# A change to a kernel

A Trainium2 kernel in raw Bass. Each change is traced through the code before it is run; then its result is given, and at the end why.

## The inputs

The reference program's inputs, by name, type and shape:

~~~text
x: float32 [8, 512, 256]
ctx_1024: float32 [8, 64, 256]
mask_BxS2_bf1: bool [8, 64]
mask_Bx1x1xS2_ff1: float32 [8, 1, 1, 64]
mask_SxS2_ik1: int32 [512, 64]
g_xattn: float32 [4]
g_ffn: float32 [4]
L0_xattn_Wq: float32 [256, 256]
L0_xattn_bq: float32 [256]
L0_xattn_Wkv: float32 [256, 512]
L0_xattn_bkv: float32 [512]
L0_xattn_Wo: float32 [256, 256]
L0_xattn_bo: float32 [256]
L0_ffn_gamma_light: float32 [256]
L0_ffn_wq_light: float32 [256, 512]
L0_ffn_wkv_light: float32 [256, 1024]
L0_ffn_wo_light: float32 [512, 256]
L0_ffn_q_routing_token: float32 [256]
L0_ffn_kv_routing_token: float32 [256]
L0_ffn_gamma_heavy: float32 [256]
L0_ffn_wq_heavy: float32 [256, 512]
L0_ffn_wkv_heavy: float32 [1024, 256]
L0_ffn_wo_heavy: float32 [512, 256]
L1_xattn_Wq: float32 [256, 256]
L1_xattn_bq: float32 [256]
L1_xattn_Wk: float32 [256, 256]
L1_xattn_bk: float32 [256]
L1_xattn_Wv: float32 [256, 256]
L1_xattn_bv: float32 [256]
L1_xattn_Wo: float32 [256, 256]
L1_xattn_bo: float32 [256]
L1_ffn_ln_gamma: float32 [256]
L1_ffn_ln_beta: float32 [256]
L1_ffn_fc1_q: int32 [256, 1024]
L1_ffn_fc1_scales: float32 [2, 1024]
L1_ffn_fc1_bias: float32 [1024]
L1_ffn_fc2_q: int32 [1024, 256]
L1_ffn_fc2_scales: float32 [8, 256]
L1_ffn_fc2_bias: float32 [256]
L2_xattn_Wq: float32 [256, 256]
L2_xattn_bq: float32 [256]
L2_xattn_Wk: float32 [256, 256]
L2_xattn_bk: float32 [256]
L2_xattn_Wv: float32 [256, 256]
L2_xattn_bv: float32 [256]
L2_ffn_wf: float32 [256, 256]
L2_ffn_uf: float32 [256, 256]
L2_ffn_bf: float32 [256]
L2_ffn_wi: float32 [256, 256]
L2_ffn_ui: float32 [256, 256]
L2_ffn_bi: float32 [256]
L2_ffn_wc: float32 [256, 256]
L2_ffn_uc: float32 [256, 256]
L2_ffn_bc: float32 [256]
L2_ffn_wo: float32 [256, 256]
L2_ffn_uo: float32 [256, 256]
L2_ffn_bo: float32 [256]
L2_ffn_in_c: float32 [256]
L3_xattn_w_q: float32 [256, 256]
L3_xattn_b_q: float32 [256]
L3_xattn_w_k: float32 [256, 256]
L3_xattn_b_k: float32 [256]
L3_xattn_w_v: float32 [256, 256]
L3_xattn_b_v: float32 [256]
L3_xattn_w_o: float32 [256, 256]
L3_xattn_b_o: float32 [256]
L3_ffn_gate_w: float32 [8, 256]
L3_ffn_rms_w: float32 [256]
L3_ffn_W1: float32 [8, 704, 256]
L3_ffn_W2: float32 [8, 704, 256]
L3_ffn_W3: float32 [8, 256, 704]
~~~

## The kernel

This version passes the check below. Parts that the changes do not touch are left out, as marked.

~~~python
from contextlib import ExitStack
from math import exp
import concourse.bass as bass
from concourse import mybir
import numpy as np
F32 = mybir.dt.float32
BF16 = mybir.dt.bfloat16
I32 = mybir.dt.int32
U8 = mybir.dt.uint8
ALU = mybir.AluOpType
ACT = mybir.ActivationFunctionType
AX_X = mybir.AxisListType.X
P = 128
B, S, D = 8, 512, 256
TB = S // P
NT = B * TB
KD = D // P
SC = 64
NH, HD = 16, 16
HH = NH // KD
NP = HH // 2
G = 4
GR = P // G
VW = HD + 1
LN_EPS = 1e-5
STAGES = ["L0_xattn", "L0_ffn", "L1_xattn", "L1_ffn", "L2_xattn", "L2_ffn", "L3_xattn", "L3_ffn"]
NE, DE = 8, 704
KE = -(-DE // P)
HE = DE // 2
MOE_TILES = 2 * B * S // P + NE - 1
E_N = 2 * KD * DE + KE * D
MOE_N = 3400
def shape_constants():
# ... lines 34 to 37 left out
    half = np.arange(2)
    for name, scale in (("of_head8", 64 ** -0.5), ("of_head4", 0.25)):
# ... lines 40 to 65 left out
def constant_columns():
    at, cols = 0, {}
# ... lines 68 to 73 left out
CONST_AT, CONST_N = constant_columns()
W_N, A_N = 9216, 17100
# ... lines 76 to 85 left out
        self.tensor, self.at, self.end = tensor, first, end
    def take(self, *shape):
        n = 1
        for s in shape:
            n *= s
        ap = self.tensor[:, self.at:self.at + n]
        self.at += n
        assert self.at <= self.end, (self.at, self.end)
        if len(shape) == 2:
            ap = ap.rearrange("p (a b) -> p a b", b=shape[1])
        elif len(shape) == 3:
            ap = ap.rearrange("p (a b c) -> p a b c", b=shape[1], c=shape[2])
        elif len(shape) == 4:
            ap = ap.rearrange("p (a b c d) -> p a b c d", b=shape[1], c=shape[2], d=shape[3])
        return ap
class Order:
    def __init__(self, eng, sem):
        self.eng, self.sem, self.base, self.k, self.i, self.per = eng, sem, 0, 0, None, 0
    def mark(self, ins):
        ins.then_inc(self.sem, 1)
        self.k += 1
    def turn(self, i, per):
        self.base, self.i, self.per, self.k = self.base + self.k, i, per, 0
# ... lines 109 to 111 left out
    def settle(self, back=0):
        v = self.base + self.k - back
        self.eng.wait_ge(self.sem, v if self.i is None else self.i * self.per + v)
class Names:
    pass
def flamingo_kernel(nc, T, out, stages):
    ctx = ExitStack()
    with ctx:
# ... lines 120 to 130 left out
            def take(name):
                if len(taken) < len(held):
                    num = held[len(taken)].num
                    nc.release_semaphore(held[len(taken)])
                    held[len(taken)] = nc.alloc_semaphore(name=name, num=num)
                else:
                    held.append(nc.alloc_semaphore(name=name))
                taken.append(held[len(taken)].num)
                numbers[k % 2] = taken
                return held[len(taken) - 1]
            return take
        x_all = sb("x_all", [P, NT + TB, D])
        consts = sb("consts", [P, CONST_N])
        ctx2T = sb("ctx2T", [P, KD, B, 2 * SC])
        tg = sb("tg", [P, 8])
        minus_half = sb("minus_half", [P, TB])
# ... lines 147 to 149 left out
        xnT = sb("xnT", [P, KD, S])
        stats = sb("stats", [P, TB, 6])
        mean_var = sb("mean_var", [P, TB, 2])
        var_eps = sb("var_eps", [P, TB])
        rstd = sb("rstd", [P, TB])
        moe_small = sb("moe_small", [P, MOE_N])
        PS = ctx.enter_context(nc.psum_tensor("PS", [P, 8, 512], F32))
        def const(name, rows=P):
            at, n = CONST_AT[name]
            return consts[0:rows, at:at + n]
        ident = const("ident")
# ... lines 161 to 167 left out
        x_updated = sem("x_updated")
        zeros_ready = sem("zeros_ready")
        sems_cleared = sem("sems_cleared")
        spare = sem("spare")
# ... lines 172 to 176 left out
        for k, name in enumerate(stages):
# ... lines 178 to 182 left out
            half = STAGES.index(name) % 2
# ... lines 184 to 204 left out
        def dve_layernorm(dve, order, s, i, last_read=None):
            for t in range(TB):
                order.mark(dve.bn_stats(stats[:, t, :], x_all[:, i * TB + t, :]))
            order.settle()
            dve.sem_inc(spare, 1)
            for t in range(TB):
                order.mark(dve.bn_aggr(mean_var[:, t, :], stats[:, t, :]))
            order.settle()
            dve.tensor_scalar(var_eps[:], mean_var[:, :, 1], LN_EPS, None, ALU.add).then_inc(s.var_ready, 1)
            dve.wait_ge(s.rstd_ready, i + 1)
            dve.wait_ge(s.xnT_psum, KD * i)
            if last_read is not None:
                dve.wait_ge(*last_read)
            for t in range(TB):
                dve.tensor_scalar(xn[:, t, :], x_all[:, i * TB + t, :], mean_var[:, t, 0:1], rstd[:, t:t + 1],
                                  ALU.subtract, ALU.mult).then_inc(s.ln_ready, 1)
# ... lines 221 to 235 left out
        LN_MARKS = 2 * TB
# ... lines 237 to 246 left out
        def pool_rstd(pool, s, i):
            pool.wait_ge(s.var_ready, i + 1)
            nc.gpsimd.tensor_tensor(rstd[:], var_eps[:], minus_half[:], ALU.pow).then_inc(s.rstd_ready, 1)
        def pe_transpose_xn(pe, s, i, banks=(0, 1), src=None, ready=None):
            src = xn if src is None else src
            for k in range(KD):
                for t in range(TB):
                    if k == 0:
                        pe.wait_ge(ready or s.ln_ready, TB * i + t + 1)
                    last = nc.tensor.transpose(PS[:, banks[k], t * P:(t + 1) * P], src[:, t, k * P:(k + 1) * P], ident)
                last.then_inc(s.xnT_psum, 1)
        def act_copy_xnT(act, s, i, banks=(0, 1)):
            for k in range(KD):
                act.wait_ge(s.xnT_psum, KD * i + k + 1)
                nc.scalar.activation(xnT[:, k, :], PS[:, banks[k], :], ACT.Copy).then_inc(s.xnT_ready, 1)
        env = Names()
        env.LN_MARKS, env.PS, env.act_copy_xnT, env.const = LN_MARKS, PS, act_copy_xnT, const
        env.ctx2T, env.dve_layernorm, env.ident, env.mean_var = ctx2T, dve_layernorm, ident, mean_var
        env.minus_half, env.nc, env.ones_bf = minus_half, nc, ones_bf
        env.pe_transpose_xn, env.pool_rstd, env.rstd, env.spare = pe_transpose_xn, pool_rstd, rstd, spare
        env.stage_start, env.stats, env.var_eps, env.x_all = stage_start, stats, var_eps, x_all
        env.x_updated, env.xn, env.xnT, env.zeros_ready = x_updated, xn, xnT, zeros_ready
        env.x_loaded = x_loaded
        env.pool_order, env.ln_stats, env.ln_variance, env.ln_apply = pool_order, ln_stats, ln_variance, ln_apply
        def load_x(sp, b):
            sp.dma_start(x_all[:, b * TB:(b + 1) * TB, :], T["x"][b].rearrange("(t p) d -> p t d", p=P)).then_inc(x_loaded[min(b, 2)], 16)
        def clear_sems(sp, k):
            for lo, hi in runs(clears[k]):
                last = sp.sem_clear(range(lo, hi))
            last.then_inc(sems_cleared, 1)
        env.clear_sems, env.sems_cleared = clear_sems, sems_cleared
        @block.sync
        def _(sp):
            for k, s in enumerate(plans):
                if k > 0:
                    sp.wait_ge(x_updated, NT * k)
                if k >= 2 and not s.handed:
                    clear_sems(sp, k)
                if s.name == "L1_xattn":
                    clear_sems(sp, k + 1)
                if k == 0:
                    for dst, src in s.first_loads:
                        sp.dma_start(dst, src).then_inc(s.keys_loaded, 16)
                    load_x(sp, 0)
                    for dst, src in s.loads:
                        sp.dma_start(dst, src).then_inc(s.weights_loaded, 16)
                    for b in range(1, B):
                        load_x(sp, b)
                for later in plans[k + 1:k + 2]:
                    for dst, src in later.first_loads:
                        sp.dma_start(dst, src).then_inc(later.keys_loaded, 16)
                    for dst, src in later.loads:
# ... lines 299 to 304 stand in the diff
                    if later.handed and later.front:
                        for entered in (s.xnT_psum, s.xnT_ready, s.ln_ready, s.rstd_ready):
                            sp.wait_ge(entered, 1)
                        clear_sems(sp, k + 1)
        @block.gpsimd
        def _(pool):
            nc.gpsimd.memset(minus_half[:], -0.5).then_inc(pool_order, 1)
            pool.wait_ge(pool_order, 1)
            order = Order(pool, pool_order)
            order.k = 1
            for s in plans:
                stage_start(pool, s)
                s.pool(pool, order, env, s)
        @block.scalar
        def _(act):
# ... lines 320 to 323 left out
            act.dma_start(tg[:, 0:4], T["g_xattn"].rearrange("(a n) -> a n", a=1).broadcast_to([P, 4])).then_inc(gates_loaded, 16)
            act.dma_start(tg[:, 4:8], T["g_ffn"].rearrange("(a n) -> a n", a=1).broadcast_to([P, 4])).then_inc(gates_loaded, 16)
            act.wait_ge(gates_loaded, 32)
            nc.scalar.activation(tg[:], tg[:], ACT.Tanh).then_inc(gates_ready, 1)
            for k in range(KD):
                act.wait_ge(ctx_psum, k + 1)
                src = PS[:, k, :].rearrange("p (b s) -> p b s", s=SC)
                for e in range(2):
                    nc.scalar.activation(ctx2T[:, k, :, e * SC:(e + 1) * SC], src, ACT.Copy).then_inc(ctx_ready, 1)
# ... lines 333 to 363 left out
    take = s.w.take
    s.wq, s.wk, s.wv, s.wo = take(KD, D), take(KD, D), take(KD, D), take(KD, D)
    s.bq, s.bk, s.bv, s.bo = take(KD), take(KD), take(D), take(D)
    s.of_head, s.minus_max, s.sums = take(2), take(KD, P), take(GR)
# ... lines 368 to 387 left out
    s.kT = take(KD, B * SC)
    s.vbd = take(B, D)
    s.max, s.maxT = take(S), take(S)
    take = s.a.take
# ... lines 392 to 394 left out
    s.mean_var, s.var_eps, s.rstd = take(NT, 2), take(NT), take(NT)
    s.probsT = take(KD, 4, S)
# ... lines 397 to 400 left out
        s.a.at = s.previous.back_end
    if s.masked:
        s.keep = take(B * SC)
# ... lines 404 to 408 left out
    s.handed = s.previous if L != "L0" else None
# ... lines 410 to 412 left out
    s.sems = {n: sem(f"{s.name}_{n}") for n in (
        "k_psum", "k_ready", "v_psum", "v_ready", "keys", "zeroed", "setup", "q_psum", "q_ready", "swap_psum", "swap_read", "q_roped",
        "scores", "max_ready", "maxT_psum", "maxT_ready", "shifted_psum", "exp_ready", "pv_psum",
        "den_psum", "recip_ready", "o_ready", "y_psum", "biased")}
# ... lines 417 to 424 left out
def wait_for(eng, sem, value):
    if not (isinstance(value, int) and value <= 0):
        eng.wait_ge(sem, value)
def all_turns(eng, turn, order=None, marks=0):
    turn(0, 0, first=True)
    with eng.Fori(0, (B - 2) // 2) as j:
        if order is not None:
            order.turn(j, 2 * marks)
        turn(2 * j + 1, 1)
        turn(2 * j + 2, 0)
    if order is not None:
        order.end((B - 2) // 2)
    turn(B - 1, 1, ahead=False)
    turn(B, 0, ahead=False, drain=True)
BANK_O, BANK_DEN, BANK_M = 4, 5, 6
def xattn_pe(pe, e, s):
    PS, nc = e.PS, e.nc
# ... lines 442 to 446 left out
        last.then_inc(s.sems["k_psum"], 1)
# ... lines 448 to 451 left out
        pe.wait_ge(s.sems["k_ready"], KD)
# ... lines 453 to 456 left out
        wait_for(pe, s.sems["v_ready"], 2 * (p - 1))
# ... lines 458 to 461 left out
        last.then_inc(s.sems["v_psum"], 1)
# ... lines 463 to 478 left out
    def scores(b, f):
# ... lines 480 to 483 left out
        wait_for(pe, s.sems["exp_ready"], 2 * (b - 1) + f)
# ... lines 485 to 496 left out
        last.then_inc(s.sems["scores"], 1)
# ... lines 498 to 500 left out
            pe.wait_ge(s.sems["v_ready"], B)
# ... lines 502 to 517 left out
    def values(b, f):
        if b == 0 and f == 0:
            pe.wait_ge(s.sems["v_ready"], B)
        pe.wait_ge(s.sems["exp_ready"], 2 * b + f + 1)
        wait_for(pe, s.sems["o_ready"], KD * b + f)
        for c in range(G):
            at = (G * f + c) * GR
# ... lines 525 to 544 left out
    if m:
        yT = routing_yT(e)
    def turn_y(b):
        pe.wait_ge(m.sems["y_ready"], TB * (b + 1))
# ... lines 549 to 569 left out
        nc.tensor.matmul(out, e.const("before"), m.picked[:, TB * NE:(2 * TB + 1) * NE], start=True, stop=False)
# ... lines 571 to 581 left out
        now, before, old, route, place = turn_of(s, n)
# ... lines 583 to 661 left out
    u.rows = T["unit_rows"].rearrange("(b t p) d -> b p t d", p=P, t=TB)
    c = Carver(small, 0, MOE_N)
    u.sum, u.minus_mean, u.ssq, u.rstd, u.n2 = (c.take(NT) for _ in range(5))
    u.rnorm, u.scale, u.norm, u.shift, u.raw, u.dots = (c.take(NT) for _ in range(6))
    u.first = c.at
    u.unit = c.take(2, TB, D)
    u.end = c.at + S
    u.sems = {n: sem(f"{s.name}_unit_{n}") for n in ("summed", "mean", "squared", "scaled", "ready", "product", "dot", "dots")}
# ... lines 670 to 680 left out
def unit_rows(act, e, u, b):
    act.wait_ge(u.sems["scaled"], b + 1)
    for t in range(TB):
        n = b * TB + t
        e.nc.scalar.activation(u.unit[:, b % 2, t, :], e.x_all[:, n, :], ACT.Identity, bias=u.shift[:, n:n + 1],
                             scale=u.scale[:, n:n + 1]).then_inc(u.sems["ready"], 1)
# ... lines 687 to 690 left out
        e.nc.scalar.activation(tile, tile, ACT.Copy, accum_out=u.raw[:, b * TB + t:b * TB + t + 1]).then_inc(u.sems["dot"], 1)
# ... lines 692 to 700 left out
def xattn_act(act, order, e, s):
    PS, nc = e.PS, e.nc
    handed = s.handed if s.front else None
# ... lines 704 to 707 left out
        act.wait_ge(s.sems["k_psum"], f + 1)
        nc.scalar.activation(s.kT[:, f, :], PS[:, s.k_bank + f, :], ACT.Identity, bias=s.bk[:, f:f + 1]).then_inc(s.sems["k_ready"], 1)
# ... lines 710 to 713 left out
    def query(b, f):
# ... lines 715 to 718 left out
        nc.scalar.activation(s.raw[:, f, :] if s.rope else s.qT[:, b % 3, f, :], PS[:, BANK_M + f, :], ACT.Identity,
                             bias=s.bq[:, f:f + 1]).then_inc(s.sems["q_ready"], 1)
    def exponentials(b, f):
        act.wait_ge(s.sems["shifted_psum"], 2 * b + f + 1)
        bias = dict(bias=s.bias_of_key[:, s.of_turn[b]:s.of_turn[b] + 1]) if s.masked else {}
        nc.scalar.activation(s.probsT[:, f, :, :], PS[:, 0:G, :], ACT.Exp, **bias).then_inc(s.sems["exp_ready"], 1)
# ... lines 725 to 729 left out
        yT = routing_yT(e)
# ... lines 731 to 756 left out
                                 bias=m.shift[:, b % 2, t:t + 1], scale=m.scale[:, b % 2, t:t + 1]).then_inc(m.sems["y_ready"], 1)
# ... lines 758 to 761 left out
                                 scale=m.res_scale[:, b % 2, t:t + 1]).then_inc(m.sems["residual"], 1)
        act.wait_ge(m.sems["residual"], TB * (b + 1))
# ... lines 764 to 804 left out
        now, before, old, route, place = turn_of(s, n)
# ... lines 806 to 840 left out
def xattn_dve(dve, order, e, s):
    PS = e.PS
    handed = s.handed if s.front else None
    def stats(b):
# ... lines 845 to 881 left out
    dve.wait_ge(s.sems["k_ready"], KD)
# ... lines 883 to 903 left out
    def place_values(p):
        dve.wait_ge(s.sems["v_psum"], p + 1)
        dve.wait_ge(s.sems["zeroed"], 2)
        src = PS[:, BANK_O + p % 2, :].rearrange("p (b j e d) -> p b j e d", b=2, e=2, d=HD)
        dst = s.vbd[:, 2 * p:2 * p + 2, :].rearrange("p b (j e d) -> p b j e d", e=2, d=HD)
        bv = s.bv.rearrange("p (o j e d) -> p o j e d", o=1, e=2, d=HD)
# ... lines 910 to 912 left out
                .then_inc(s.sems["v_ready"], 1)
# ... lines 914 to 925 left out
        dve.wait_ge(s.sems["scores"], 2 * b + f + 1)
# ... lines 927 to 1013 left out
    def norm_scales(b):
        par = b % 2
        dve.wait_ge(m.sems["norm_rstd"], b + 1)
        wait_for(dve, m.sems["residual"], TB * (b - 1))
# ... lines 1018 to 1031 left out
    dve.tensor_scalar(s.gbo, s.bo, s.gate, None, ALU.mult).then_inc(s.sems["setup"], 1)
# ... lines 1033 to 1038 left out
        now, before, old, route, place = turn_of(s, n)
        last = route and n >= B + 2
# ... lines 1041 to 1093 left out
def xattn_pool(pool, order, e, s):
# ... lines 1095 to 1105 left out
    handed = s.handed if m else None
# ... lines 1107 to 1120 left out
    pool.wait_ge(s.sems["setup"], 1)
# ... lines 1122 to 1131 left out
        wait_for(pool, m.sems["residual"], TB * (b - 1))
        nc.gpsimd.tensor_tensor(m.rstd[:, b % 2, :, :].rearrange("p c t -> p (c t)"), m.var.rearrange("p c t -> p (c t)"),
                                m.minus_half, ALU.pow).then_inc(m.sems["norm_rstd"], 1)
    def row_ends(b):
        y, par = m.y_rows[b % Y_BUFS], b % 2
        pool.wait_ge(m.sems["share_ready"], b + 1)
        pool.wait_ge(m.sems["y_ready"], TB * (b + 1))
# ... lines 1139 to 1169 left out
        nc.gpsimd.tensor_tensor(u.shift[:, c], u.minus_mean[:, c], u.scale[:, c], ALU.mult).then_inc(u.sems["scaled"], 1)
# ... lines 1171 to 1177 left out
                    .then_inc(c.sems["setup"], 1)
# ... lines 1179 to 1211 left out
    for n in range(s.turns):
        now, before, old, route, place = turn_of(s, n)
# ... lines 1214 to 1221 left out
        if place:
            if now:
                pool.wait_ge(s.sems["scores"], 2 * n + 2)
# ... lines 1225 to 1228 left out
FF = 1024
KF = FF // P
def plan_ffn1(s, T, sem, small):
    take = s.w.take
    s.w1, s.w2 = take(KD, FF), take(KF, D)
    s.sc1, s.sc2 = take(KD, FF), take(KF, D)
    s.b1, s.gamma, s.beta, s.b2 = take(KF), take(KD), take(KD), take(D)
    n = {c: T["L1_ffn_" + c] for c in ("q1", "q2", "sc1", "sc2", "b1", "gamma", "beta", "b2")}
    s.q1, s.q2 = s.w1.bitcast(I32), s.w2.bitcast(I32)
    s.loads += [(s.q1, n["q1"].rearrange("p (k n) -> p k n", k=KD)), (s.q2, n["q2"].rearrange("p (k n) -> p k n", k=KF)),
                (s.sc1.rearrange("p k n -> p (k n)"), n["sc1"].broadcast_to([P, KD * FF])),
                (s.sc2.rearrange("p k n -> p (k n)"), n["sc2"].broadcast_to([P, KF * D])),
                (s.b1, n["b1"]), (s.gamma, n["gamma"]), (s.beta, n["beta"]), (s.b2, n["b2"].broadcast_to([P, D]))]
    take = s.a.take
    s.yT = take(KF, S)
    s.a.at = s.previous.recip_end
    s.xng, s.hT = take(TB, D), take(KD, S)
# ... lines 1246 to 1291 stand in the diff
    if w == 0:
        dve.wait_ge(s.weights_loaded, 16 * len(s.loads))
        order.mark(dve.scalar_tensor_tensor(s.w1, s.q1, 128.0, s.sc1, ALU.subtract, ALU.mult))
        order.mark(dve.tensor_scalar(s.half_gate, s.gate, 0.5, None, ALU.mult))
    else:
        order.mark(dve.scalar_tensor_tensor(s.w2, s.q2, 128.0, s.sc2, ALU.subtract, ALU.mult))
        order.settle()
        dve.tensor_scalar(s.gb2, s.b2, s.half_gate, None, ALU.mult).then_inc(s.sems["setup"], 1)
def ffn1_first_norm(dve, order, e, s, i):
    dve.wait_ge(e.x_updated, s.x_before - NT + TB * (i + 1))
    for t in range(TB):
        order.mark(dve.bn_stats(e.stats[:, t, :], e.x_all[:, (B - 1 - i) * TB + t, :]))
    order.settle()
    for t in range(TB):
        order.mark(dve.bn_aggr(e.mean_var[:, t, :], e.stats[:, t, :]))
    order.settle()
    dve.tensor_scalar(e.var_eps[:], e.mean_var[:, :, 1], LN_EPS, None, ALU.add).then_inc(s.var_ready, 1)
def ffn1_second_norm(dve, order, e, s, i):
    dve.wait_ge(s.rstd_ready, i + 1)
    wait_for(dve, s.xnT_psum, KD * i)
    wait_for(dve, s.sems["residual"], 2 * i)
    for t in range(TB):
        dve.tensor_scalar(e.xn[:, t, :], e.x_all[:, (B - 1 - i) * TB + t, :], e.mean_var[:, t, 0:1], e.rstd[:, t:t + 1],
                          ALU.subtract, ALU.mult).then_inc(s.ln_ready, 1)
    dve.wait_ge(s.ln_ready, TB * (i + 1))
    for t in range(TB):
        order.mark(dve.bn_stats(e.stats[:, t, :], e.xn[:, t, :]))
    order.settle()
    for t in range(TB):
        order.mark(dve.bn_aggr(e.mean_var[:, t, :], e.stats[:, t, :]))
    order.settle()
    dve.tensor_scalar(e.var_eps[:], e.mean_var[:, :, 1], LN_EPS, None, ALU.add).then_inc(s.sems["var2_ready"], 1)
def ffn1_rows(dve, order, e, s, i):
    dve.wait_ge(s.sems["rstd2_ready"], i + 1)
    for t in range(TB):
        dve.tensor_scalar(s.hn[:, t, :], e.xn[:, t, :], e.mean_var[:, t, 0:1], e.rstd[:, t:t + 1],
# ... lines 1328 to 1347 stand in the diff
        pool.wait_ge(s.sems["var2_ready"], i + 1)
        nc.gpsimd.tensor_tensor(e.rstd[:], e.var_eps[:], e.minus_half[:], ALU.pow).then_inc(s.sems["rstd2_ready"], 1)
    front(0)
    gate = s.gate.rearrange("p (o d) -> p o d", o=1).broadcast_to([P, TB, D])
    bias = s.gb2.rearrange("p (o d) -> p o d", o=1).broadcast_to([P, TB, D])
    for i in range(B):
        tiles = e.x_all[:, (B - 1 - i) * TB:(B - i) * TB, :]
        pool.wait_ge(s.sems["hn_ready"], TB * (i + 1))
        nc.gpsimd.tensor_tensor(s.xng, e.xn[:], gate, ALU.mult).then_inc(s.sems["residual"], 1)
        pool.wait_ge(s.sems["residual"], 2 * i + 1)
# ... lines 1358 to 1363 stand in the diff
    take = s.w.take
    s.wq, s.wk, s.wv = take(KD, D), take(KD, D), take(KD, D)
    s.bq, s.bk, s.bv = take(KD), take(KD), take(D)
    s.mask = take(TB, SC)
    n = {c: T[f"{s.name}_{c}"] for c in ("wq", "wk", "wv", "bq", "bk", "bv")}
    for c, w in (("wq", s.wq), ("wk", s.wk), ("wv", s.wv)):
# ... lines 1370 to 1524 stand in the diff
        s.loads.append((s.wx[g], T[f"L2_ffn_w{n}"].rearrange("p (k n) -> p k n", k=KD)))
        s.loads.append((s.wc[g], T[f"L2_ffn_u{n}"].rearrange("p (k n) -> p k n", k=KD)))
        s.loads.append((s.bg[:, g, :], T[f"L2_ffn_b{n}"]))
    s.loads += [(s.wo, T["L2_ffn_wo"].rearrange("p (k n) -> p k n", k=KD)),
                (s.uo, T["L2_ffn_uo"].rearrange("p (k n) -> p k n", k=KD)),
                (s.bo, T["L2_ffn_bo"].broadcast_to([P, D])), (s.c0, T["L2_ffn_in_c"])]
    take = s.a.take
    s.cT = take(KD, S)
    s.gates = take(3, KD, S)
    s.a.at = s.a.end - (NT + TB) * D
    s.own = take(NT, D)
    s.last = take(TB, D)
    s.sems = {n: sem(f"{s.name}_{n}") for n in (
        "gate_psum", "gate_ready", "c_ready", "own_psum", "own_ready", "last_psum", "last_ready", "sum_ready", "pool_sum", "tanh_ready")}
    s.looks_ahead = True
    s.pe, s.act, s.dve, s.pool = ffn2_pe, ffn2_act, ffn2_dve, ffn2_pool
def ffn2_pe(pe, e, s):
    PS, nc = e.PS, e.nc
# ... lines 1543 to 1546 left out
    with pe.Fori(0, B) as i:
        pe.wait_ge(s.xnT_ready, KD * (i + 1))
# ... lines 1549 to 1574 left out
def ffn2_act(act, order, e, s):
    PS, nc = e.PS, e.nc
# ... lines 1577 to 1579 left out
    with act.Fori(0, B) as i:
        act.wait_ge(s.sems["c_ready"], i + 1)
        for g in range(3):
            for m in range(KD):
                act.wait_ge(s.sems["gate_psum"], NG * i + KD * g + m + 1)
                nc.scalar.activation(s.gates[:, g, m, :], PS[:, 2 + KD * g + m, :], ACT.Tanh if g == 2 else ACT.Sigmoid,
                                     bias=s.bg[:, g, m:m + 1]).then_inc(s.sems["gate_ready"], 1)
# ... lines 1587 to 1598 left out
        last = e.PS[:, 2:4, :].rearrange("p b (t d) -> p (b t) d", d=D)
# ... lines 1600 to 1616 left out
    PS = e.PS
# ... lines 1618 to 1644 left out
Y_BUFS = 3
# ... lines 1646 to 1649 left out
    m.hT = c.take(2, KE, P)
# ... lines 1651 to 1653 left out
    m.stats, m.mean_var = c.take(TB, 6), c.take(TB, 2)
    m.var, m.rstd, m.minus_half, m.minus_gate = c.take(2, TB), c.take(2, 2, TB), c.take(2 * TB), c.take(1)
    m.scale = m.rstd[:, :, 1, :]
# ... lines 1657 to 1662 left out
    m.pos, m.next, m.ahead = c.take(TB * NE), c.take(NE), c.take(NE)
# ... lines 1664 to 1670 left out
    m.sems = {n: sem(f"{s.name}_{n}") for n in (
        "norm_var", "norm_rstd", "norm_ready", "y_ready", "residual", "yT_psum", "yT_ready", "lr_psum", "lr_ready",
        "xn_shift", "diff_ready", "ratio_ready", "share_ready", "picked", "ranks_psum", "ranks_ready", "slots", "meta_ready")}
# ... lines 1674 to 1684 left out
def plan_moe(s, T, sem, small):
# ... lines 1686 to 1688 left out
    first = W_N - 2 * E_N
# ... lines 1690 to 1747 left out
def moe_pe(pe, e, s):
# ... lines 1749 to 1759 left out
    def widen(j):
# ... lines 1761 to 1766 left out
        for g in range(2):
            for half in range(2):
                for k in range(KD):
                    at = (g * KD + k) * DE + half * HE
# ... lines 1771 to 1782 left out
    def narrow(j):
# ... lines 1784 to 1786 left out
        for n in range(KE):
            at = 2 * KD * DE + n * D
# ... lines 1789 to 1803 left out
def moe_act(act, order, e, s):
# ... lines 1805 to 1826 left out
    def silu(j):
        for half in range(2):
            act.wait_ge(s.sems["up_psum"], 2 * j + half + 1)
            wait_for(act, s.sems["hT_psum"], 2 * (j - 1))
            nc.scalar.activation(m.h[:, j % 2, half * HE:(half + 1) * HE], PS[:, 1 + half, 0:HE], ACT.Silu)\
                .then_inc(s.sems["silu_ready"], 1)
# ... lines 1833 to 1929 left out
CH, CD = 8, 64
# ... lines 1931 to 1996 left out
LIGHT_STEPS = B * CT
HEAVY_STEPS = 2 * LIGHT_STEPS
SCORE_STEP = LIGHT_STEPS // 2 + 2
RANK_STEP = SCORE_STEP + 1
RANKS_PER_STEP = 3
# ... lines 2002 to 2688 left out
~~~

## The check

Each version is built for the chip and then run in the instruction-level simulator with its race detector on. The run must end, and the outputs must be finite and agree with the reference within bounds. A version can fail by a data race, a semaphore race, a deadlock, NaN or inf, wrong values, a read of memory that it has not written, or a refusal by the build. The simulator fills memory that was never written with NaN and refuses most reads of bytes that still belong to an earlier tile.

## Change 1, to the kernel above

~~~diff
--- before.py
+++ after.py
@@ -299,6 +299,10 @@
                         sp.dma_start(dst, src).then_inc(later.weights_loaded, 16)
                     if later.early_sync_program:
                         later.early_sync_program(sp, env, later)
+                if s.name == "L1_ffn":
+                    for entered, at in ((s.sems["up_psum"], 1), (s.xnT_ready, 1), (s.var_ready, 2), (s.rstd_ready, 1)):
+                        sp.wait_ge(entered, at)
+                    clear_sems(sp, k + 1)
                 if s.sync_program:
                     s.sync_program(sp, env, s)
                 for later in plans[k + 1:k + 2]:
@@ -1246,46 +1250,90 @@
     s.a.at = s.previous.a.at
     s.hn, s.gb2, s.half_gate = take(TB, D), take(D), take(1)
     s.sems = {n: sem(f"{s.name}_{n}") for n in (
-        "setup", "var2_ready", "rstd2_ready", "hn_ready", "up_psum", "y_ready", "down_psum", "residual")}
+        "setup", "var2_ready", "rstd2_ready", "hn_ready", "up_psum", "y_ready", "down_psum", "residual", "added")}
     s.handed = s.previous
     s.pe, s.act, s.dve, s.pool = ffn1_pe, ffn1_act, ffn1_dve, ffn1_pool
 def ffn1_front_pe(pe, e, s, i):
     e.pe_transpose_xn(pe, s, i, src=s.hn, ready=s.sems["hn_ready"])
 def ffn1_pe(pe, e, s):
     PS, nc = e.PS, e.nc
+    x = s.next
+    def up(i, n):
+        if n >= 2:
+            pe.wait_ge(s.sems["y_ready"], KF * i + n - 1)
+        for k in range(KD):
+            last = nc.tensor.matmul(PS[:, 2 + n % 2, :], s.w1[:, k, n * P:(n + 1) * P], s.hT[:, k, :],
+                                    start=k == 0, stop=k == KD - 1)
+        last.then_inc(s.sems["up_psum"], 1)
+    def down(i, t):
+        wait_for(pe, s.sems["added"], TB * i + t - 1)
+        pe.wait_ge(s.sems["y_ready"], KF * (i + 1))
+        for n in range(KF):
+            last = nc.tensor.matmul(PS[:, 6 + t % 2, 0:D], s.yT[:, n, t * P:(t + 1) * P], s.w2[:, n, :],
+                                    start=n == 0, stop=n == KF - 1)
+        last.then_inc(s.sems["down_psum"], 1)
     for i in range(B):
         pe.wait_ge(s.xnT_ready, KD * (i + 1))
-        for n in range(KF):
-            if n >= 4:
-                pe.wait_ge(s.sems["y_ready"], KF * i + n - 3)
-            for k in range(KD):
-                last = nc.tensor.matmul(PS[:, 2 + n % 4, :], s.w1[:, k, n * P:(n + 1) * P], s.hT[:, k, :],
-                                        start=k == 0, stop=k == KD - 1)
-            last.then_inc(s.sems["up_psum"], 1)
-        for t in range(TB):
-            if t == TB - 1 and i + 1 < B:
-                ffn1_front_pe(pe, e, s, i + 1)
-            pe.wait_ge(e.x_updated, s.x_before + TB * i + max(t - 1, 0))
-            pe.wait_ge(s.sems["y_ready"], KF * (i + 1))
-            for n in range(KF):
-                last = nc.tensor.matmul(PS[:, 6 + t % 2, 0:D], s.yT[:, n, t * P:(t + 1) * P], s.w2[:, n, :],
-                                        start=n == 0, stop=n == KF - 1)
-            last.then_inc(s.sems["down_psum"], 1)
+        for n in range(4):
+            up(i, n)
+        if i > 0:
+            xattn2_turn_rows(pe, e, x, i - 1)
+        for n in range(4, 6):
+            up(i, n)
+        if i > 0:
+            xattn2_scores(pe, e, x, i - 1)
+        for n in range(6, KF):
+            up(i, n)
+        if i == 0:
+            xattn2_keys(pe, e, x)
+        down(i, 0)
+        if i == 0:
+            xattn2_queries_of_keys(pe, e, x, 0)
+            xattn2_queries_of_keys(pe, e, x, 1)
+        else:
+            xattn2_turn_probs(pe, e, x, i - 1)
+        down(i, 1)
+        if i == 0:
+            xattn2_queries_of_keys(pe, e, x, 2)
+            xattn2_values_of_keys(pe, e, x, 0)
+        else:
+            xattn2_out(pe, e, x, i - 1)
+        down(i, 2)
+        if i == 0:
+            xattn2_values_of_keys(pe, e, x, 1)
+            pe.wait_ge(x.sems["v_ready"], B // 2)
+        else:
+            pe.wait_ge(e.x_updated, s.x_before + 2 * TB * i)
+        if i + 1 < B:
+            ffn1_front_pe(pe, e, s, i + 1)
+        down(i, 3)
 def ffn1_act(act, order, e, s):
     PS, nc = e.PS, e.nc
+    x = s.next
     act.wait_ge(s.weights_loaded, 16 * len(s.loads))
     def front(i):
         for k in range(KD):
             act.wait_ge(s.xnT_psum, KD * i + k + 1)
             nc.scalar.activation(s.hT[:, k, :], PS[:, k, :], ACT.Identity, bias=s.beta[:, k:k + 1],
                                  scale=s.gamma[:, k:k + 1]).then_inc(s.xnT_ready, 1)
+    def silu(i, n):
+        act.wait_ge(s.sems["up_psum"], KF * i + n + 1)
+        if n == 0:
+            wait_for(act, s.sems["down_psum"], TB * i)
+        nc.scalar.activation(s.yT[:, n, :], PS[:, 2 + n % 2, :], ACT.Silu, bias=s.b1[:, n:n + 1]).then_inc(s.sems["y_ready"], 1)
     front(0)
     for i in range(B):
-        for n in range(KF):
-            act.wait_ge(s.sems["up_psum"], KF * i + n + 1)
-            if n == 0:
-                wait_for(act, s.sems["down_psum"], TB * i)
-            nc.scalar.activation(s.yT[:, n, :], PS[:, 2 + n % 4, :], ACT.Silu, bias=s.b1[:, n:n + 1]).then_inc(s.sems["y_ready"], 1)
+        for n in range(4):
+            silu(i, n)
+        if i > 0:
+            xattn2_copy_rows(act, e, x, i - 1)
+        for n in range(4, KF):
+            silu(i, n)
+        if i == 0:
+            xattn2_copy_keys(act, e, x)
+        else:
+            xattn2_exponentials(act, e, x, i - 1)
+            xattn2_copy_probs(act, e, x, i - 1)
         if i + 1 < B:
             front(i + 1)
 def ffn1_weights(dve, order, e, s, w):
@@ -1328,20 +1376,42 @@
                           ALU.subtract, ALU.mult).then_inc(s.sems["hn_ready"], 1)
 def ffn1_dve(dve, order, e, s):
     PS = e.PS
+    x = s.next
+    def add_down(i, t):
+        dve.wait_ge(s.sems["down_psum"], TB * i + t + 1)
+        if t == 0:
+            dve.wait_ge(s.sems["residual"], 2 * (i + 1))
+        tile = e.x_all[:, (B - 1 - i) * TB + t, :]
+        dve.scalar_tensor_tensor(tile, PS[:, 6 + t % 2, 0:D], s.half_gate, tile, ALU.mult, ALU.add)\
+            .then_inc(s.sems["added"], 1)
     for i in range(B):
+        if i > 0:
+            xattn2_norm(dve, order, e, x, i - 1)
         if i + 1 < B:
             ffn1_first_norm(dve, order, e, s, i + 1)
+        if i > 0:
+            xattn2_rows(dve, e, x, i - 1)
+        if i + 1 < B:
             ffn1_second_norm(dve, order, e, s, i + 1)
             ffn1_rows(dve, order, e, s, i + 1)
-        for t in range(TB):
-            dve.wait_ge(s.sems["down_psum"], TB * i + t + 1)
-            if t == 0:
-                dve.wait_ge(s.sems["residual"], 2 * (i + 1))
-            tile = e.x_all[:, (B - 1 - i) * TB + t, :]
-            dve.scalar_tensor_tensor(tile, PS[:, 6 + t % 2, 0:D], s.half_gate, tile, ALU.mult, ALU.add)\
-                .then_inc(e.x_updated, 1)
+        if i > 0:
+            xattn2_shift(dve, order, e, x, i - 1)
+            xattn2_sums(dve, order, e, x, i - 1)
+        else:
+            xattn2_masks(dve, order, e, x)
+        add_down(i, 0)
+        add_down(i, 1)
+        if i > 0:
+            xattn2_add(dve, e, x, i - 1)
+        else:
+            xattn2_add_bias(dve, e, x, 0)
+        add_down(i, 2)
+        if i == 0:
+            xattn2_add_bias(dve, e, x, 1)
+        add_down(i, 3)
 def ffn1_pool(pool, order, e, s):
     nc = e.nc
+    x = s.next
     pool.wait_ge(s.sems["setup"], 1)
     def front(i):
         e.pool_rstd(pool, s, i)
@@ -1358,6 +1428,8 @@
         order.mark(nc.gpsimd.tensor_tensor(s.xng, s.xng, bias, ALU.add))
         order.settle()
         nc.gpsimd.tensor_tensor(tiles, tiles, s.xng, ALU.add).then_inc(s.sems["residual"], 1)
+        if i > 0:
+            xattn2_power(pool, e, x, i - 1)
         if i + 1 < B:
             front(i + 1)
 def plan_xattn2(s, T, sem, small):
@@ -1370,155 +1442,184 @@
         s.loads.append((w, n[c].rearrange("p (k n) -> p k n", k=KD)))
     s.loads += [(s.bq, n["bq"]), (s.bk, n["bk"]), (s.bv, n["bv"].broadcast_to([P, D])),
                 (s.mask.bitcast(I32), T["mask_L2"].rearrange("(t p) s -> p t s", p=P))]
+    s.a.at = s.a.at + KF * S
     take = s.a.take
     s.keep, s.bias = take(TB, SC), take(TB, SC)
+    s.rows = take(TB, D)
+    s.mean_var, s.var_eps, s.rstd = take(TB, 2), take(TB), take(TB)
     s.kT = take(KD, B * SC)
     s.bq_wide = take(KD, P)
     s.qk = take(KD, B * SC)
     s.qk_bias = take(B * SC)
     s.v = take(B, D)
-    s.sc, s.probs = take(2, TB, SC), take(2, TB, SC)
+    s.sc, s.probs = take(TB, SC), take(TB, SC)
     s.maxes, s.sums, s.scale = take(TB), take(TB), take(TB)
     s.probsT = take(TB, P)
+    s.handed = s.previous
     s.sems = {n: sem(f"{s.name}_{n}") for n in (
-        "k_psum", "k_ready", "qk_psum", "qk_ready", "v_psum", "v_ready", "setup", "scores", "shifted_ready",
-        "exp_ready", "pT_psum", "pT_ready", "out_psum", "scaled")}
-    s.pe, s.act, s.dve, s.pool = xattn2_pe, xattn2_act, xattn2_dve, xattn2_pool
-def xattn2_pe(pe, e, s):
-    PS, nc = e.PS, e.nc
+        "k_psum", "k_ready", "qk_psum", "qk_ready", "v_psum", "v_ready", "scores", "shifted_ready",
+        "exp_ready", "pT_psum", "pT_ready", "out_psum")}
+    s.pe, s.act, s.dve, s.pool = xattn2_last_pe, xattn2_last_act, xattn2_last_dve, xattn2_last_pool
+X2_BANK_S, X2_BANK_PT = 4, 5
+def xattn2_keys(pe, e, s):
+    pe.wait_ge(e.sems_cleared, s.k - 1)
     pe.wait_ge(s.weights_loaded, 16 * len(s.loads))
     for f in range(KD):
         for k in range(KD):
-            last = nc.tensor.matmul(PS[:, f, :], s.wk[:, k, f * P:(f + 1) * P], e.ctx2T[:, k, :, 0:SC],
-                                    start=k == 0, stop=k == KD - 1)
+            last = e.nc.tensor.matmul(e.PS[:, 4 + f, :], s.wk[:, k, f * P:(f + 1) * P], e.ctx2T[:, k, :, 0:SC],
+                                      start=k == 0, stop=k == KD - 1)
         last.then_inc(s.sems["k_psum"], 1)
-    pe.wait_ge(s.sems["k_ready"], KD + 1)
-    for f in range(KD + 1):
+def xattn2_queries_of_keys(pe, e, s, f):
+    if f == 0:
+        pe.wait_ge(s.sems["k_ready"], KD + 1)
+    if f == 2:
+        pe.wait_ge(s.sems["qk_ready"], 1)
+    for k in range(KD):
+        lhsT = s.wq[:, k, f * P:(f + 1) * P] if f < KD else s.bq_wide[:, k, :]
+        last = e.nc.tensor.matmul(e.PS[:, 4 + f % 2, :], lhsT, s.kT[:, k, :], start=k == 0, stop=k == KD - 1)
+    last.then_inc(s.sems["qk_psum"], 1)
+def x2_value_bank(b):
+    return (0, 0, 1, 1, 5, 5, 4, 4)[b]
+def xattn2_values_of_keys(pe, e, s, half):
+    for b in range(half * B // 2, (half + 1) * B // 2):
+        if b >= B // 2:
+            pe.wait_ge(s.sems["qk_ready"], 2 if x2_value_bank(b) == 5 else 3)
         for k in range(KD):
-            lhsT = s.wq[:, k, f * P:(f + 1) * P] if f < KD else s.bq_wide[:, k, :]
-            last = nc.tensor.matmul(PS[:, 2 + f, :], lhsT, s.kT[:, k, :], start=k == 0, stop=k == KD - 1)
-        last.then_inc(s.sems["qk_psum"], 1)
-    for b in range(B):
-        if b >= 2:
-            pe.wait_ge(s.sems["v_ready"], b - 1)
+            last = e.nc.tensor.matmul(e.PS[0:SC, x2_value_bank(b), b % 2 * D:(b % 2 + 1) * D], e.ctx2T[:, k, b, 0:SC], s.wv[:, k, :],
+                                      start=k == 0, stop=k == KD - 1)
+        if b % 2 == 1:
+            last.then_inc(s.sems["v_psum"], 1)
+def xattn2_turn_rows(pe, e, s, j):
+    e.pe_transpose_xn(pe, s, j, src=s.rows)
+def xattn2_scores(pe, e, s, j):
+    b = B - 1 - j
+    pe.wait_ge(s.sems["qk_ready"], KD + 1)
+    pe.wait_ge(s.xnT_ready, KD * (j + 1))
+    if j == 0:
+        pe.wait_ge(s.sems["v_ready"], B)
+    wait_for(pe, s.sems["shifted_ready"], j)
+    for t in range(TB):
         for k in range(KD):
-            last = nc.tensor.matmul(PS[0:SC, 5 + b % 2, 0:D], e.ctx2T[:, k, b, 0:SC], s.wv[:, k, :],
-                                    start=k == 0, stop=k == KD - 1)
-        last.then_inc(s.sems["v_psum"], 1)
-    pe.wait_ge(s.sems["setup"], 1)
-    e.pe_transpose_xn(pe, s, 0)
-    def turn(i, par, first=False, ahead=True, drain=False):
-        if not drain:
-            pe.wait_ge(s.xnT_ready, KD * (i + 1))
-            wait_for(pe, s.sems["shifted_ready"], i - 1)
-            for t in range(TB):
-                for k in range(KD):
-                    rhs = s.qk[:, k, :].rearrange("p (b s) -> p b s", s=SC)[:, bass.ds(i, 1), :]
-                    last = nc.tensor.matmul(PS[:, 2 + par, t * SC:(t + 1) * SC], e.xnT[:, k, t * P:(t + 1) * P], rhs,
-                                            start=k == 0, stop=k == KD - 1)
-            last.then_inc(s.sems["scores"], 1)
-        if not first:
-            pe.wait_ge(s.sems["exp_ready"], i)
-            pe.sem_inc(e.spare, 1)
-            for t in range(TB):
-                last = nc.tensor.transpose(PS[0:SC, 4, t * P:(t + 1) * P], s.probs[:, 1 - par, t, :], e.ident)
-            last.then_inc(s.sems["pT_psum"], 1)
-        if ahead:
-            e.pe_transpose_xn(pe, s, i + 1)
-        if not first:
-            pe.wait_ge(s.sems["pT_ready"], i)
-            pe.wait_ge(e.x_updated, s.x_before + TB * (i - 1))
-            pe.sem_inc(e.spare, 1)
-            for t in range(TB):
-                last = nc.tensor.matmul(PS[:, 5 + t // 2, t % 2 * D:(t % 2 + 1) * D], s.probsT[0:SC, t, :],
-                                        s.v[0:SC, bass.ds(i - 1, 1), :], start=True, stop=True)
-                if t % 2 == 1:
-                    last.then_inc(s.sems["out_psum"], 1)
-    all_turns(pe, turn)
-def xattn2_act(act, order, e, s):
-    PS, nc = e.PS, e.nc
+            last = e.nc.tensor.matmul(e.PS[:, X2_BANK_S, t * SC:(t + 1) * SC], e.xnT[:, k, t * P:(t + 1) * P],
+                                      s.qk[:, k, b * SC:(b + 1) * SC], start=k == 0, stop=k == KD - 1)
+    last.then_inc(s.sems["scores"], 1)
+def xattn2_turn_probs(pe, e, s, j):
+    pe.wait_ge(s.sems["exp_ready"], j + 1)
+    wait_for(pe, s.sems["pT_ready"], j)
+    for t in range(TB):
+        last = e.nc.tensor.transpose(e.PS[0:SC, X2_BANK_PT, t * P:(t + 1) * P], s.probs[:, t, :], e.ident)
+    last.then_inc(s.sems["pT_psum"], 1)
+def xattn2_out(pe, e, s, j):
+    pe.wait_ge(s.sems["pT_ready"], j + 1)
+    for t in range(TB):
+        last = e.nc.tensor.matmul(e.PS[:, t // 2, t % 2 * D:(t % 2 + 1) * D], s.probsT[0:SC, t, :], s.v[0:SC, B - 1 - j, :],
+                                  start=True, stop=True)
+        if t % 2 == 1:
+            last.then_inc(s.sems["out_psum"], 1)
+def xattn2_copy_keys(act, e, s):
+    act.wait_ge(e.sems_cleared, s.k - 1)
     act.wait_ge(s.weights_loaded, 16 * len(s.loads))
     for f in range(KD):
         act.wait_ge(s.sems["k_psum"], f + 1)
-        nc.scalar.activation(s.kT[:, f, :], PS[:, f, :], ACT.Identity, bias=s.bk[:, f:f + 1]).then_inc(s.sems["k_ready"], 1)
+        e.nc.scalar.activation(s.kT[:, f, :], e.PS[:, 4 + f, :], ACT.Identity, bias=s.bk[:, f:f + 1]).then_inc(s.sems["k_ready"], 1)
     for f in range(KD + 1):
         act.wait_ge(s.sems["qk_psum"], f + 1)
-        nc.scalar.activation(s.qk[:, f, :] if f < KD else s.qk_bias, PS[:, 2 + f, :], ACT.Copy).then_inc(s.sems["qk_ready"], 1)
-    e.act_copy_xnT(act, s, 0)
-    def turn(i, par, first=False, ahead=True, drain=False):
-        if not first:
-            act.wait_ge(s.sems["pT_psum"], i)
-            nc.scalar.activation(s.probsT[0:SC, :, :], PS[0:SC, 4, :].rearrange("p (t n) -> p t n", n=P), ACT.Copy)\
-                .then_inc(s.sems["pT_ready"], 1)
-        if ahead:
-            act.wait_ge(s.sems["scores"], i + 1)
-            e.act_copy_xnT(act, s, i + 1)
-        if not drain:
-            act.wait_ge(s.sems["shifted_ready"], i + 1)
-            wait_for(act, s.sems["scaled"], i - 1)
-            nc.scalar.activation(s.probs[:, par, :, :], s.sc[:, par, :, :], ACT.Exp).then_inc(s.sems["exp_ready"], 1)
-    all_turns(act, turn)
-def xattn2_dve(dve, order, e, s):
-    PS = e.PS
+        e.nc.scalar.activation(s.qk[:, f, :] if f < KD else s.qk_bias, e.PS[:, 4 + f % 2, :], ACT.Copy).then_inc(s.sems["qk_ready"], 1)
+def xattn2_copy_rows(act, e, s, j):
+    wait_for(act, s.sems["scores"], j)
+    e.act_copy_xnT(act, s, j)
+def xattn2_exponentials(act, e, s, j):
+    act.wait_ge(s.sems["shifted_ready"], j + 1)
+    wait_for(act, s.sems["pT_psum"], j)
+    e.nc.scalar.activation(s.probs, s.sc, ACT.Exp).then_inc(s.sems["exp_ready"], 1)
+def xattn2_copy_probs(act, e, s, j):
+    act.wait_ge(s.sems["pT_psum"], j + 1)
+    wait_for(act, s.sems["out_psum"], 2 * j)
+    e.nc.scalar.activation(s.probsT[0:SC, :, :], e.PS[0:SC, X2_BANK_PT, :].rearrange("p (t n) -> p t n", n=P), ACT.Copy)\
+        .then_inc(s.sems["pT_ready"], 1)
+def xattn2_masks(dve, order, e, s):
+    dve.wait_ge(e.sems_cleared, s.k - 1)
     dve.wait_ge(s.weights_loaded, 16 * len(s.loads))
     dve.tensor_copy(s.bq_wide, s.bq.rearrange("p (k o) -> p k o", o=1).broadcast_to([P, KD, P])).then_inc(s.sems["k_ready"], 1)
     order.mark(dve.tensor_scalar(s.keep, s.mask.bitcast(I32), 0.0, None, ALU.not_equal))
     order.settle()
     order.mark(dve.tensor_scalar(s.bias, s.keep, 1.0, 1e9, ALU.subtract, ALU.mult))
-    for b in range(B):
-        dve.wait_ge(s.sems["v_psum"], b + 1)
-        dve.tensor_tensor(s.v[0:SC, b, :], PS[0:SC, 5 + b % 2, 0:D], s.bv[0:SC, :], ALU.add).then_inc(s.sems["v_ready"], 1)
-    dve.wait_ge(s.sems["qk_ready"], KD + 1)
-    dve.wait_ge(s.sems["v_ready"], B)
-    dve.sem_inc(s.sems["setup"], 1)
-    e.dve_layernorm(dve, order, s, 0)
-    def turn(i, par, first=False, ahead=True, drain=False):
-        if ahead:
-            e.dve_layernorm(dve, order, s, i + 1)
-        if not drain:
-            dve.wait_ge(s.sems["scores"], i + 1)
-            wait_for(dve, s.sems["exp_ready"], i - 1)
-            wait_for(dve, s.sems["shifted_ready"], i)
-            sc = s.sc[:, par, :, :]
-            qk_bias = s.qk_bias.rearrange("p (b s) -> p b s", s=SC)[:, bass.ds(i, 1), :].broadcast_to([P, TB, SC])
-            order.mark(dve.tensor_tensor(sc, PS[:, 2 + par, 0:TB * SC].rearrange("p (t s) -> p t s", s=SC), qk_bias, ALU.add))
-            order.settle()
-            order.mark(dve.tensor_tensor(sc, sc, s.keep, ALU.mult))
-            order.settle()
-            order.mark(dve.tensor_tensor(sc, sc, s.bias, ALU.add))
-            order.settle()
-            order.mark(dve.tensor_reduce(s.maxes, sc, AX_X, ALU.max))
-            order.settle()
-            dve.tensor_tensor(sc, sc, s.maxes.rearrange("p (t o) -> p t o", o=1).broadcast_to([P, TB, SC]), ALU.subtract)\
-                .then_inc(s.sems["shifted_ready"], 1)
-        if not first:
-            dve.wait_ge(s.sems["exp_ready"], i)
-            dve.wait_ge(e.x_updated, s.x_before + TB * (i - 1))
-            order.mark(dve.tensor_reduce(s.sums, s.probs[:, 1 - par, :, :], AX_X, ALU.add))
-            order.settle()
-            order.mark(dve.reciprocal(s.scale, s.sums))
-            order.settle()
-            dve.sem_inc(s.sems["scaled"], 1)
-            order.mark(dve.tensor_scalar(s.scale, s.scale, s.gate, None, ALU.mult))
-            order.settle()
-            for t in range(TB):
-                dve.wait_ge(s.sems["out_psum"], 2 * (i - 1) + t // 2 + 1)
-                tile = e.x_all[:, (i - 1) * TB + t, :]
-                dve.scalar_tensor_tensor(tile, PS[:, 5 + t // 2, t % 2 * D:(t % 2 + 1) * D], s.scale[:, t:t + 1], tile,
-                                         ALU.mult, ALU.add).then_inc(e.x_updated, 1)
-    all_turns(dve, turn, order, e.LN_MARKS + 7)
-def xattn2_pool(pool, order, e, s):
-    e.pool_rstd(pool, s, 0)
-    def turn(i, par, first=False, ahead=True, drain=False):
-        if ahead:
-            e.pool_rstd(pool, s, i + 1)
-    all_turns(pool, turn)
+def xattn2_add_bias(dve, e, s, half):
+    for b in range(half * B // 2, (half + 1) * B // 2):
+        dve.wait_ge(s.sems["v_psum"], b // 2 + 1)
+        dve.tensor_tensor(s.v[0:SC, b, :], e.PS[0:SC, x2_value_bank(b), b % 2 * D:(b % 2 + 1) * D], s.bv[0:SC, :], ALU.add)\
+            .then_inc(s.sems["v_ready"], 1)
+def xattn2_norm(dve, order, e, s, j):
+    dve.wait_ge(s.previous.sems["added"], TB * (j + 1))
+    for t in range(TB):
+        order.mark(dve.bn_stats(e.stats[:, t, :], e.x_all[:, (B - 1 - j) * TB + t, :]))
+    order.settle()
+    for t in range(TB):
+        order.mark(dve.bn_aggr(s.mean_var[:, t, :], e.stats[:, t, :]))
+    order.settle()
+    dve.tensor_scalar(s.var_eps, s.mean_var[:, :, 1], LN_EPS, None, ALU.add).then_inc(s.var_ready, 1)
+def xattn2_power(pool, e, s, j):
+    pool.wait_ge(s.var_ready, j + 1)
+    e.nc.gpsimd.tensor_tensor(s.rstd, s.var_eps, e.minus_half[:], ALU.pow).then_inc(s.rstd_ready, 1)
+def xattn2_rows(dve, e, s, j):
+    dve.wait_ge(s.rstd_ready, j + 1)
+    wait_for(dve, s.xnT_psum, KD * j)
+    for t in range(TB):
+        dve.tensor_scalar(s.rows[:, t, :], e.x_all[:, (B - 1 - j) * TB + t, :], s.mean_var[:, t, 0:1], s.rstd[:, t:t + 1],
+                          ALU.subtract, ALU.mult).then_inc(s.ln_ready, 1)
+def xattn2_shift(dve, order, e, s, j):
+    b = B - 1 - j
+    dve.wait_ge(s.sems["scores"], j + 1)
+    qk_bias = s.qk_bias[:, b * SC:(b + 1) * SC].rearrange("p (o s) -> p o s", o=1).broadcast_to([P, TB, SC])
+    order.mark(dve.tensor_tensor(s.sc, e.PS[:, X2_BANK_S, 0:TB * SC].rearrange("p (t s) -> p t s", s=SC), qk_bias, ALU.add))
+    order.settle()
+    order.mark(dve.tensor_tensor(s.sc, s.sc, s.keep, ALU.mult))
+    order.settle()
+    order.mark(dve.tensor_tensor(s.sc, s.sc, s.bias, ALU.add))
+    order.settle()
+    order.mark(dve.tensor_reduce(s.maxes, s.sc, AX_X, ALU.max))
+    order.settle()
+    dve.tensor_tensor(s.sc, s.sc, s.maxes.rearrange("p (t o) -> p t o", o=1).broadcast_to([P, TB, SC]), ALU.subtract)\
+        .then_inc(s.sems["shifted_ready"], 1)
+def xattn2_sums(dve, order, e, s, j):
+    dve.wait_ge(s.sems["exp_ready"], j + 1)
+    order.mark(dve.tensor_reduce(s.sums, s.probs, AX_X, ALU.add))
+    order.settle()
+    order.mark(dve.reciprocal(s.scale, s.sums))
+    order.settle()
+    order.mark(dve.tensor_scalar(s.scale, s.scale, s.gate, None, ALU.mult))
+    order.settle()
+def xattn2_add(dve, e, s, j):
+    for t in range(TB):
+        dve.wait_ge(s.sems["out_psum"], 2 * j + t // 2 + 1)
+        tile = e.x_all[:, (B - 1 - j) * TB + t, :]
+        dve.scalar_tensor_tensor(tile, e.PS[:, t // 2, t % 2 * D:(t % 2 + 1) * D], s.scale[:, t:t + 1], tile,
+                                 ALU.mult, ALU.add).then_inc(e.x_updated, 2)
+def xattn2_last_pe(pe, e, s):
+    xattn2_turn_rows(pe, e, s, B - 1)
+    xattn2_scores(pe, e, s, B - 1)
+    xattn2_turn_probs(pe, e, s, B - 1)
+    xattn2_out(pe, e, s, B - 1)
+def xattn2_last_act(act, order, e, s):
+    xattn2_copy_rows(act, e, s, B - 1)
+    xattn2_exponentials(act, e, s, B - 1)
+    xattn2_copy_probs(act, e, s, B - 1)
+def xattn2_last_dve(dve, order, e, s):
+    xattn2_norm(dve, order, e, s, B - 1)
+    xattn2_rows(dve, e, s, B - 1)
+    xattn2_shift(dve, order, e, s, B - 1)
+    xattn2_sums(dve, order, e, s, B - 1)
+    xattn2_add(dve, e, s, B - 1)
+def xattn2_last_pool(pool, order, e, s):
+    xattn2_power(pool, e, s, B - 1)
 GATES = ("f", "i", "c")
 def plan_ffn2(s, T, sem, small):
+    s.w.at = s.w.at + 2 * KD * FF
     take = s.w.take
     s.wx = [take(KD, D) for _ in GATES]
     s.wc = [take(KD, D) for _ in GATES]
     s.wo, s.uo = take(KD, D), take(KD, D)
+    s.w.at = s.previous.previous.w.at
     s.bg = take(3, KD)
     s.bo, s.c0 = take(D), take(KD)
     for g, n in enumerate(GATES):
~~~

### Trace

1. Hunks in order.
- Sync block, stage `L1_ffn` (k=3): waits `up_psum` 1, `xnT_ready` 1, `var_ready` 2, `rstd_ready` 1, then `clear_sems(sp, 4)`.
- `plan_ffn1`: adds the semaphore `added`.
- `ffn1_pe`: up banks 2..5 become 2, 3; down keeps 6, 7; L2 attention helpers are interleaved on banks 0, 1, 4, 5.
- `ffn1_act`, `ffn1_dve`, `ffn1_pool`: the same interleaving. `x_updated` now rises by 2 per tile in `xattn2_add`.
- `plan_xattn2`: activations start after `KF * S`; `rows`, `mean_var`, `var_eps` and `rstd` are new; `sc` and `probs` become single; `handed` is set.
- The xattn2 functions become per-batch helpers, batch B-1-j, with turn 7 last.
- `plan_ffn2`: weights move past `2 * KD * FF`, small ones after L1_ffn's end.

2. x_updated arithmetic. L1_ffn starts at 96. Batch j adds 4 tiles x 2 = 8, eight batches 64, final 160 = NT*5. SP at k=4 waits 128, met after j=3, so L2_ffn's weights load while L1_ffn still runs. Do they hit `w1` or `w2`? L1_ffn takes 2048 four times, then 8+2+2+256, ending at 8460. L2_ffn's eight 512-element matrices sit at 4096..8192, which is `sc1` and `sc2`. Their last reader, `ffn1_weights`, precedes every add on DVE. The small loads take 6+256+2 from 8460 to 8724, under 9216. No overlap.

3. Activation room. From 4096: 512+1024+16+1024+256+1024+512+2048+512+12+512 = 7452, ending at 11548 of 17100. `yT` is 0..4096. `xng` and `hT` begin at `recip_end`, whose lines are left out; the printed part of L1_xattn shows a 4096-element `probsT` behind hidden takes. Nothing printed shows a collision.

4. PE at i=0. The old `x_updated` wait before down is gone; could down(0,0) overwrite bank 6 while L1_xattn's result is read? `xattn2_keys` comes first and waits `sems_cleared` at s.k-1 = 3, and SP increments it after its wait for 96. The removed wait is replaced.
Keys use banks 4, 5. Queries f=0, 1 wait `k_ready` 3 (two ACT, one DVE); f=2 reuses bank 4 after `qk_ready` 1. Values b=0..3 use banks 0, 0, 1, 1, whose old contents ACT read before `xnT_ready` 2. Values b=4, 5 use bank 5 after `qk_ready` 2, and b=6, 7 bank 4 after 3. `front(1)` reuses banks 0, 1 after `v_ready` 4, exactly the DVE reads of those banks.

5. Up and down. up(1,4) waits `y_ready` 8+3 = 11: silu(1,2) has left bank 2. up(1,5) waits 12. down(1,0) waits `added` 3, so tile 2 of i=0 has left bank 6; down(1,1) waits 4 for bank 7. The last trip waits 27 to 30 on the same pattern. The counts fit.

6. Trip i=1 for a cycle. DVE: norm(0) waits `added` 4, its own; first_norm(2); rows(0) waits x `rstd_ready` 1 from Pool's power(0). Pool reaches that after `hn_ready` 8, given by DVE at i=0. PE turns the rows after up 3; ACT copies them after silu 3; scores(0) waits `qk_ready` 3, `xnT_ready` 2, `v_ready` 8. DVE second_norm(2) needs `residual` 4, which Pool gives before power(0). shift(0) needs scores, exponentials need shift, turn_probs needs `exp_ready`, out needs `pT_ready`. add(0) brings `x_updated` to 104, the value PE awaits before front(2). At i=7 the wait is 96+56 = 152 = seven batches. No cycle.

7. Single buffers. `sc` is rewritten by shift(j) after sums(j-1) waited `exp_ready` j. `probs` is rewritten after `shifted_ready` j+1 (behind sums on DVE) and `pT_psum` j. `probsT` waits `out_psum` 2j, `rows` waits `xnT_psum` 2j, bank 4 waits `shifted_ready` j, bank 5 waits `pT_ready` j. `rstd` is rewritten after `var_ready` j+1, behind rows(j-1). Each reuse has its line.

8. The clear. `take` reuses numbers by `k % 2`, so plan 4 has plan 2's numbers, which L1_xattn left non-zero; hence the clear. SP's four waits show every engine has entered L1_ffn, so old waits are over. The other side needs each engine's first wait on a plan 4 semaphore to follow the clear. PE: `xattn2_keys` waits `sems_cleared` 3. ACT: `xattn2_copy_keys` does. DVE: `xattn2_masks` does. Pool: which line does it?

9. Pool by hand. i=0: front(0), `hn_ready` 4, residual, front(1). i=1: `pool.wait_ge(s.sems["hn_ready"], 8)`, residual, then `xattn2_power`: `pool.wait_ge(s.var_ready, j + 1)`, that is x.var_ready at 1. No `sems_cleared` wait stands here. Is there an indirect one? `hn_ready` 8 comes from `ffn1_rows(1)`, which DVE issues in trip 0 before `xattn2_masks`. front(1) waits `var_ready` 2 and `var2_ready`, also from before the masks. The transposes behind `xnT_psum` 2, which DVE awaited, precede `xattn2_keys`. `stage_start` is left out, but for L1_ffn it runs at stage entry, and the new clear itself needs Pool's `rstd_ready` 1, which with the printed code comes from inside `ffn1_pool`; it cannot hold Pool until this clear.

10. Consequence. Nothing orders SP's clear with Pool's wait for x.var_ready at 1. If SP is late issuing loads, the number can still hold L1_xattn's increments, Pool passes, and the pow reads `var_eps` before DVE writes it; its `rstd_ready` increment may be wiped too. If SP is early, results are right. The genuine increment comes after the masks and so after the clear, but the wait can also be met by old increments. Whether L1_xattn raises exactly this number is in omitted lines, though L1_ffn and both L2 stages use `var_ready` for their norms and the numbering repeats per parity.

11. Remaining: the `weights_loaded` increments are issued before `clear_sems(sp, 4)`. In the earlier code loads of plan 4 were likewise issued before its clear, and the clear list is not printed, so no fault is shown. The values groups in one bank complete one after another, so a start flag clearing the bits, as the Trainium skill's PSUM page describes, harms no open sum.

12. Weighing. Data, banks and liveness hold. The open place is Pool's first wait on a recycled semaphore, the only engine of four without the `sems_cleared` wait. Forecast: a semaphore race. What could rescue the run is a detector that credits the wait with the order of the increment that met it.

Verdict before the run: it fails with a semaphore race (chance of passing: 35 in 100).

### Result

The version failed with a semaphore race.

~~~text
SemaphoreRace: Pool (I-931) waits for semaphore $125 L2_xattn_var_ready >= 1 but is not ordered after SP (I-238) (cleared it to 0), which can make it false again: on hardware the wait may pass before that, after it, or never.
~~~

## Trying a fix

Steps 9 and 10 found it: the wait of I-931 is `pool.wait_ge(s.var_ready, j + 1)` at j = 0, on $125, and I-238 belongs to SP's `clear_sems(sp, k + 1)`. Pool alone lacks the wait for `sems_cleared` at s.k - 1 = 3, so `xattn2_power` gets it.

~~~diff
--- before.py
+++ after.py
@@ -1560,4 +1560,6 @@
     dve.tensor_scalar(s.var_eps, s.mean_var[:, :, 1], LN_EPS, None, ALU.add).then_inc(s.var_ready, 1)
 def xattn2_power(pool, e, s, j):
+    if j == 0:
+        pool.wait_ge(e.sems_cleared, s.k - 1)
     pool.wait_ge(s.var_ready, j + 1)
     e.nc.gpsimd.tensor_tensor(s.rstd, s.var_eps, e.minus_half[:], ALU.pow).then_inc(s.rstd_ready, 1)
~~~

Pool's first wait on a plan 4 number now follows the clear, and so does its `rstd_ready` increment. No cycle arises: SP's four counts are met before `xattn2_power` at j = 0. The remaining risk is a hidden second fault: `s.own` of L2_ffn starts at 7884, inside L2_xattn's buffers that end at 11548, and the lines that order its writes are left out. A pass is likely. Chance of passing: 75 in 100.

The patched version passed the check.

The run confirms the cause: the one added wait is enough for this checker. It cures the fault, since the clear now comes before Pool's first wait on the recycled set; later turns follow on Pool. It gives up no printed overlap. The try's sentence on SP's four counts says too much: Pool can reach the added wait before `up_psum` is 1. What rules out a cycle is that none of the four counts needs `xattn2_power`. The risk at 7884 rested on left-out lines, and this run shows no fault there; the patched version was not run on a chip.

## Why change 1 failed

The checker's message supplies the rule: a wait and a clear that could make it false again need an order between them. Pool's wait belongs to the new stage, so here the clear must come first. Before the change, L2_xattn was not handed over, and its stage entry likely held Pool until the clear.

A chip is likely exposed: an uncleared count could let `pow` read `var_eps` early, and a late clear could wipe its increment. This was not run; L1_xattn's number is in left-out lines.

The trace in hindsight. The forecast was right, and by the real cause. Step 9 decided it, by showing that neither `hn_ready` 8 nor `front(1)` supplies the missing order indirectly.

The deciding counts of steps 2 to 6 hold on recount: 160, 7452 elements ending at 11548, `y_ready` 11 and 12, `added` 3 and 27 to 30, `x_updated` 104 and 152.

Step 12's doubt about the detector is settled: it objects although the genuine increment comes after the clear. Step 3 on collisions, step 10 on L1_xattn's number and step 11 on the clear list rested on left-out lines; the patched version's pass shows no fault from steps 3 and 11 in the simulator.

To carry over. When a change clears recycled semaphores early and interleaves the next stage's work, find each engine's first wait and first increment on that set, Pool's included, and show that each comes after the clear, by a wait on the clear's own signal or through a chain of other waits that starts at the clear.
